# A change to a kernel

A Trainium2 kernel in raw Bass. Each change is traced through the code before it is run; then its result is given, and at the end why.

## The inputs

From the reference program:

~~~python
kernel_name = 'mk_xattn_ffn_d1_seqx_r8_6a6c9f'
~~~

The reference program's inputs, by name, type and shape:

~~~text
x: float32 [16, 256, 128]
ctx_1024: float32 [16, 1601, 128]
mask_BxS2_ik0: int32 [16, 1601]
L0_xattn_Wq: float32 [128, 128]
L0_xattn_bq: float32 [128]
L0_xattn_Wk: float32 [128, 128]
L0_xattn_bk: float32 [128]
L0_xattn_Wv: float32 [128, 128]
L0_xattn_bv: float32 [128]
L0_ffn_norm_scale: float32 [128]
L0_ffn_w_router: float32 [8, 128]
L0_ffn_w_up: float32 [8, 512, 128]
L0_ffn_w_down: float32 [8, 128, 256]
~~~

## The kernel

This version passes the check below. Parts that the changes do not touch are left out, as marked.

~~~python
from contextlib import ExitStack
import concourse.bass as bass
from concourse import mybir
F32 = mybir.dt.float32
F32R = mybir.dt.float32r
I32 = mybir.dt.int32
U32 = mybir.dt.uint32
ALU = mybir.AluOpType
ACT = mybir.ActivationFunctionType
AX = mybir.AxisListType
P = 128
LN_EPS = 1e-5
# ... lines 13 to 16 left out
BANK = 512
def wait(eng, sem, value):
    if not isinstance(value, int) or value > 0:
        eng.wait_ge(sem, value)
def xattn_moe(nc, x, ctx_rows, ctx_cols, mask, wq_t, wk_t, wv, bq, bk, bv, norm_scale, w_router_t,
              w_up_t, w_down_t, out):
    B, SQ, D = x.shape
    SK = ctx_rows.shape[1]
    E, _, H2 = w_up_t.shape
    H = H2 // 2
    QT = SQ // P
    UNITS = B * QT
# ... lines 29 to 37 left out
    SCALE = float(D) ** -0.5
    assert D == P and QT == 2 and B % 2 == 0 and B >= 6 and GROUPS == 4 and CW <= BANK and TAIL < P and HC == 2 and E == 8
    PAIRS = B // 2
    RING = 4
    TOP_K = 2
    FIRST_UNITS = UNITS * 3 // 4
    PHASES = 2
    NB = TOP_K * UNITS + E - 1
    FULL = TOP_K * FIRST_UNITS - E + 1
    COVERED = FULL + 2 * (E - 1) + 1
    SEGMENTS = 3 * E
    REGION = (UNITS + 1) * P
    ROWS = E * REGION + (E - 1) * P
    W = D + 2
    KEPT = 8
    FILLS = 2 * E - 1
    XR = 12
# ... lines 55 to 68 stand in the diff
    out_tiles = out.rearrange("b (p t) d -> p b t d", t=QT)
    rows_in = nc.dram_tensor("rows_in", [ROWS, W], F32, kind="Internal").ap()
    parts = nc.dram_tensor("parts", [TOP_K * TOK + FILLS * P, D], F32, kind="Internal").ap()
    part_tiles = parts[0:TOP_K * TOK].rearrange("(p u c) d -> p u c d", p=P, c=TOP_K)
    mbias_dram = nc.dram_tensor("mbias_dram", [B, SK], F32, kind="Internal").ap()
    st = ExitStack()
    with st:
        def sb(name, shape, dt=F32):
            return st.enter_context(nc.sbuf_tensor(name, shape, dt))
        def sem(name):
            return st.enter_context(nc.semaphore(name))
        wqt_sb = sb("wqt_sb", [P, D])
        wqk_sb = sb("wqk_sb", [P, D])
        side_sb = sb("side_sb", [P, 1])
        wqbk_rows = sb("wqbk_rows", [P, D + 1])
        xn1_wqbk = sb("xn1_wqbk", [P, QT, D + 1])
# ... lines 85 to 101 left out
        x_in = sb("x_in", [P, 2, QT, D])
        xn1 = sb("xn1", [P, 2, QT, D + 1])
# ... lines 104 to 111 left out
        qbk = sb("qbk", [P, 2, QT])
        st1 = sb("st1", [P, QT, 6])
        mv1 = sb("mv1", [P, QT, 2])
        ve1 = sb("ve1", [P, QT])
        rstd1 = sb("rstd1", [P, QT])
        attention = sb("attention", [P, max(SKE + 2 * SK + KT * P, ROOM * TOP_K * D)])
# ... lines 118 to 146 left out
        hot = sb("hot", [P, TOP_K, UNITS, E])
        both = sb("both", [P, UNITS, E], F32R)
        seen = sb("seen", [P, UNITS + 1, E], F32R)
        kept = sb("kept", [P, KEPT, TOP_K, W])
        base_all = sb("base_all", [P, UNITS, D])
        place = sb("place", [P, TOP_K, UNITS], I32)
        spot_k = sb("spot_k", [P, TOP_K, 2, E])
        place_f = sb("place_f", [P, TOP_K, 2])
        ones = sb("ones", [P, P])
        before = sb("before", [P, P])
# ... lines 157 to 160 left out
        limit_i = sb("limit_i", [P, E, UNITS], I32)
        limit = sb("limit", [P, E, UNITS])
        regions_i = sb("regions_i", [P, SEGMENTS + 1], I32)
        regions = sb("regions", [P, SEGMENTS + 1])
        count_i = sb("count_i", [P, NB], I32)
        count_f = sb("count_f", [P, NB])
        filled = sb("filled", [P, E, UNITS])
        reached = sb("reached", [P, 3, E])
        segments = sb("segments", [P, SEGMENTS])
        starts = sb("starts", [P, SEGMENTS + 1])
        begins = sb("begins", [P, SEGMENTS + 1])
        offsets = sb("offsets", [P, SEGMENTS + 1])
        jump = sb("jump", [P, SEGMENTS])
        past = sb("past", [P, max(FULL * E, (NB - FULL) * SEGMENTS)])
        turns = sb("turns", [P, FULL])
        owner_f = sb("owner_f", [P, FULL])
        start_f = sb("start_f", [P, FULL])
        ends_f = sb("ends_f", [P, PHASES, E])
        row_end = sb("row_end", [P, E], I32)
# ... lines 180 to 187 stand in the diff
        got = attention[:, 0:ROOM * TOP_K * D].rearrange("p (u c d) -> p u c d", u=ROOM, c=TOP_K)
        ps = st.enter_context(nc.psum_tensor("ps", [P, 8, BANK], F32))
        ps_scores = ps[:, 0:SCORE_CHUNKS, 0:CW]
        ps_turn = ps[:, 4:6, :]
        ps_o = ps[:, 6, :]
        ps_misc = ps[:, 7, :]
        RANK = 384
        s_consts_qk = sem("query_key_consts_loaded")
        s_consts = sem("other_consts_loaded")
        s_wdn = sem("down_weights_loaded")
        s_wup = sem("up_weights_loaded")
        s_wup_high = sem("up_weights_high")
        s_wup_low = sem("up_weights_low")
        s_mbias = [sem(f"mbias_loaded{j}") for j in range(2)]
# ... lines 202 to 209 left out
        s_stored = sem("stored")
# ... lines 211 to 214 left out
        s_got = [sem(f"parts_loaded{n}") for n in range(UNITS // CH)]
# ... lines 216 to 236 left out
        s_up = sem("up_ready")
# ... lines 238 to 246 left out
        s_xt_high = sem("block_turned_high")
# ... lines 248 to 274 left out
        s_xn2 = sem("xn2_ready")
        s_lg = sem("logits_read")
        s_top = sem("top_ready")
        s_sd = sem("sdiff_ready")
        s_topf = sem("top_f_ready")
        s_den = sem("den_ready")
        s_w1 = sem("gate1_ready")
        s_gates = sem("gates_ready")
        s_sg = sem("sg_ready")
        s_h = sem("h_ready")
        s_y2 = sem("block_result_ready")
        s_plan = sem("dispatch_step")
        s_place = sem("places_ready")
        s_hot = sem("choices_marked")
# ... lines 289 to 294 stand in the diff
        def is_unit(u):
            return not isinstance(u, int) or 0 <= u < UNITS
        def is_block(m):
            return not isinstance(m, int) or 0 <= m < NB
        def run(eng, slot, before_steps, step):
            for u in range(UNITS - 1):
                slot(u // 4, u % 4)
            before_steps()
            for m in range(NB + 3):
                step(m)
# ... lines 305 to 310 stand in the diff
        @block.sync
        def _(sp):
            def load(i, j):
                b = 2 * i + j
                wait(sp, s_xn1, b - 1)
                wait(sp, s_xb, b - 1)
                sp.dma_start(x_in[:, j], x_tiles[b]).then_inc(s_x[j], 16)
                wait(sp, s_ctxt_low, b)
                sp.dma_start(ctxt_in[:], ctx_cols[b]).then_inc(s_ctxt, 16)
                if isinstance(i, int) and b == 0:
                    sp.wait_ge(s_mstore, 16)
                wait(sp, s_max, QT * (b - 1))
                sp.dma_start(mbias[:, j, 0:SK], mbias_dram[b].partition_broadcast(P)).then_inc(s_mbias[j], 16)
                wait(sp, s_pv, QT * (b - 1))
# ... lines 325 to 327 left out
            def load_expert(e):
                wait(sp, s_wup_low, e)
                sp.dma_start(wup_in[:].unsqueeze(1), w_up_t[bass.ds(e, 1)].rearrange("e d h -> d e h")).then_inc(s_wup, 16)
# ... lines 331 to 335 left out
            load(0, 0)
            for dst, src in ((wv_sb[:], wv), (wr_in[:], w_router_t), (bv_rows[:], bv.partition_broadcast(P)),
                             (norm_col[:], norm_scale)):
                sp.dma_start(dst, src).then_inc(s_consts, 16)
            load(0, 1)
            load_expert(0)
            for b in range(2, B):
                load(b // 2, b % 2)
                if b % 2 == 1:
                    load_expert(b // 2)
            end_regs = [sp.alloc_register(f"row_end{e}") for e in range(E)]
            start_regs = [sp.alloc_register(f"start_row{k}") for k in range(CH)]
            def fill_rest():
                sp.wait_ge(s_filler, 2)
# ... lines 350 to 356 stand in the diff
            def scattered(units):
                for r in range(KEPT):
                    sp.wait_ge(s_scat[r], 16 * TOP_K * len(range(r, units, KEPT)))
            def load_block(m):
                k = m % CH
                if m == 0:
                    sp.wait_ge(s_owner, 1)
                    scattered(FIRST_UNITS)
# ... lines 365 to 370 stand in the diff
                sent(sp, m - XR)
                row = sp.snap(start_regs[k], min_val=0, max_val=ROWS - P)
                sp.dma_start(blk_x[:, m % XR], rows_in[bass.ds(row, P)]).then_inc(s_blk[m % XR], 16)
            def load_parts(u, n):
                done = COVERED if u < FIRST_UNITS else NB
                if u in (0, FIRST_UNITS):
                    for m in range(done - XR, done):
                        sent(sp, m)
                if u == 0:
                    sp.wait_ge(s_exp, UNITS)
# ... lines 381 to 405 stand in the diff
        def _(pool):
            def make_xb(i, j):
                b = 2 * i + j
                pool.wait_ge(s_x[j], 16 * (i + 1))
                wait(pool, s_base, QT * (b - 1))
                wait(pool, s_xn2, QT * (b - 1))
                for t in range(QT):
                    last = pool.tensor_tensor(x1[:, 2 * j + t], x_in[:, j, t], bv_rows[:], ALU.add)
                last.then_inc(s_xb, 1)
            def rstd_of_x(i, j):
                pool.wait_ge(s_ve1, 2 * i + j + 1)
                wait(pool, s_xn1, 2 * i + j)
                pool.tensor_tensor(rstd1[:], ve1[:], minus_half[:], ALU.pow).then_inc(s_rs1, 1)
            def slot_first(i, k):
# ... lines 420 to 426 left out
            def slot_second(i, k):
                u = 4 * i + k
                if is_unit(u - 1):
# ... lines 430 to 436 left out
                    pool.tensor_tensor(shift2[:, j], rstd2[:, j], minus_mean[:].broadcast_to([P, 2]), ALU.mult)
                    pool.tensor_tensor(scale2[:, j], rstd2[:, j, 0:1], ones[:, 0:1], ALU.add).then_inc(s_coef, 1)
            def count_batch(b):
                at = 2 * b
                us = slice(2 * b, 2 * b + 2)
                pool.wait_ge(s_hot, 2 * b + 2)
                pool.tensor_tensor(both[:, us], hot[:, 0, us], hot[:, 1, us], ALU.add).then_inc(s_both, 1)
                pool.wait_ge(s_both, b + 1)
                for n in range(2):
                    wait(pool, s_seen, 2 * b + n)
                    pool.tensor_tensor(seen[:, at + n + 1], seen[:, at + n].bitcast(F32), both[:, 2 * b + n].bitcast(F32),
                                       ALU.add).then_inc(s_seen, 1)
            def name_results(b):
                r = 2 * b % KEPT
                pool.wait_ge(s_xn2, 2 * b + 2)
                pool.iota(kept[:, r:r + 2, :, D].bitcast(I32), pattern=[[TOP_K, 2], [1, TOP_K]], base=2 * b * TOP_K,
                          channel_multiplier=TOP_K * UNITS).then_inc(s_ids, 1)
# ... lines 454 to 480 left out
            pool.memset(ones[:], 1.0).then_inc(s_tables, 1)
            pool.iota(count_i[:], pattern=[[1, NB]], base=0, channel_multiplier=0).then_inc(s_tables, 1)
            pool.iota(region_i[:], pattern=[[REGION // P, E]], base=0, channel_multiplier=0).then_inc(s_tables, 1)
            pool.iota(limit_i[:], pattern=[[REGION, E], [P, UNITS]], base=0, channel_multiplier=0).then_inc(s_tables, 1)
            pool.iota(regions_i[:, 0:SEGMENTS], pattern=[[0, 3], [REGION, E]], base=0,
                      channel_multiplier=0).then_inc(s_tables, 1)
            pool.iota(regions_i[:, SEGMENTS:SEGMENTS + 1], pattern=[[0, 1]], base=E * REGION,
                      channel_multiplier=0).then_inc(s_tables, 1)
            pool.memset(starts[:], 0.0).then_inc(s_tables, 1)
            pool.memset(begins[:], 0.0).then_inc(s_tables, 1)
# ... lines 491 to 494 left out
            pool.affine_select(out=before[:], in_=ones[:], compare_op=ALU.is_gt, fill=0.0, base=0,
                               pattern=[[1, P]], channel_multiplier=-1).then_inc(s_tables, 1)
            pool.tensor_copy(count_f[:], count_i[:]).then_inc(s_tables, 1)
            pool.tensor_copy(ones_r[:], ones[:]).then_inc(s_tables, 1)
            pool.tensor_copy(seen[:, 0], region_i[:]).then_inc(s_tables, 1)
            pool.tensor_copy(limit[:], limit_i[:]).then_inc(s_tables, 1)
            pool.tensor_copy(regions[:], regions_i[:]).then_inc(s_tables, 1)
# ... lines 502 to 505 left out
            def slot(u):
# ... lines 507 to 522 left out
            for u in range(UNITS - 1):
                slot(u)
            for u, m in enumerate(LATE_SLOTS):
                if m < 3:
                    slot(UNITS - 1 + u)
            for m in range(NB):
                if m + 3 in LATE_SLOTS:
                    slot(UNITS - 1 + LATE_SLOTS.index(m + 3))
                if m + 2 == LATE_SLOTS[3]:
                    name_results(B - 1)
                    for n in range(2):
                        scatter(TOP_K * (UNITS - 3) + n)
                if m == LAST_RANK:
                    for n in range(2 * TOP_K):
                        scatter(TOP_K * (UNITS - 2) + n)
                send_result(m)
        @block.scalar
        def _(act):
# ... lines 541 to 545 left out
            def prep_xt(i, j):
# ... lines 547 to 549 left out
                act.activation(xt_sb[:], ps_misc[:, 0:SQ], ACT.Copy).then_inc(s_xtc, 1)
            def norm_unit(u):
# ... lines 552 to 554 left out
                act.activation(kept[:, u % KEPT, :, 0:D], x1[:, u % RING:u % RING + 1].broadcast_to([P, TOP_K, D]),
                               ACT.Identity, bias=shift2[:, u % 2, 1:2], scale=rstd2[:, u % 2, 1:2]).then_inc(s_xn2, 1)
            def add_skip(u):
                act.activation(base_all[:, u], x1[:, u % RING], ACT.Identity, bias=shift2[:, u % 2, 0:1],
# ... lines 559 to 566 left out
            def slot(i, k):
# ... lines 568 to 574 left out
                if is_unit(u - 2):
                    act.wait_ge(s_rt, u - 1)
                    wait(act, s_logits, u - 3)
                    act.activation(xnt[:, k % 2], ps_misc[:, 0:P], ACT.Copy).then_inc(s_rtc, 1)
                    add_skip(u - 2)
                wait(act, s_pv, min(u, UNITS) if isinstance(u, int) else u)
                for g in range(GROUPS - 1):
                    if is_unit(u):
                        act.wait_ge(s_turned, GROUPS * u + g + 1)
                        act.activation(probs_t[:, g * BANK:(g + 1) * BANK], ps_turn[:, g % 2],
                                       ACT.Copy).then_inc(s_pt_act, 1)
# ... lines 586 to 589 left out
                if is_unit(u):
                    act.wait_ge(s_pv, u + 1)
                    wait(act, s_attn, u - 1)
                    act.activation(o_t[:, k % 2], ps_o[:, 0:P], ACT.Copy).then_inc(s_ot, 1)
# ... lines 594 to 599 left out
            def split_ctxt(i, j):
                b = 2 * i + j
                act.wait_ge(s_ctxt, 16 * (b + 1))
                wait(act, s_scores, QT * (b - 1))
                act.activation(ctxt_high[:, j, 0:SK], ctxt_in[:], ACT.Copy).then_inc(s_ctxt_high, 1)
            def split_up_weights(e):
                act.wait_ge(s_wup, 16 * (e + 1))
                if e == 0:
                    act.wait_ge(s_consts, N_CONSTS)
                act.activation(wup_high[:, bass.ds(e, 1)], wup_in[:].unsqueeze(1), ACT.Copy,
                               scale=norm_col[:]).then_inc(s_wup_high, 1)
            prep_xt(0, 0)
            split_ctxt(0, 0)
            exp_unit(0, 0)
# ... lines 614 to 628 stand in the diff
                    act.activation(hid_t[:, m % 2], ps[:, 4 + m % 2, 0:HC * P], ACT.Copy).then_inc(s_htc, 1)
                if is_block(m - 3):
                    n = m - 3
                    act.wait_ge(s_down, n + 1)
# ... lines 633 to 639 stand in the diff
                dve.memset(spare[:, n:n + 1], 0.0)
            def ln1_stats(i, j):
                dve.wait_ge(s_x[j], 16 * (i + 1))
                for t in range(QT):
                    last = dve.bn_stats(st1[:, t], x_in[:, j, t])
                last.then_inc(s_st1, 1)
            def ln1_moments(i, j):
                dve.wait_ge(s_st1, 2 * i + j + 1)
                take_waits(0)
                for t in range(QT):
                    last = dve.bn_aggr(mv1[:, t], st1[:, t])
                last.then_inc(s_mv1, 1)
            def ln1_var(i, j):
                dve.wait_ge(s_mv1, 2 * i + j + 1)
                dve.tensor_scalar(ve1[:], mv1[:, :, 1], LN_EPS, None, ALU.add).then_inc(s_ve1, 1)
            def ln1_norm(i, j):
# ... lines 656 to 658 left out
                for t in range(QT):
                    last = dve.tensor_scalar(xn1[:, j, t, 0:D], x_in[:, j, t], mv1[:, t, 0:1], rstd1[:, t:t + 1],
                                             ALU.subtract, ALU.mult)
                last.then_inc(s_xn1, 1)
            def prep_gt(i, j):
                b = 2 * i + j
                dve.wait_ge(s_gt, b + 1)
                wait(dve, s_scores, QT * (b - 1))
                dve.tensor_scalar(gt_high[:, j], ps_misc[:, 0:SQ], side_sb[:, 0:1], None, ALU.add).then_inc(s_gth, 1)
                dve.wait_ge(s_gth, b + 1)
                dve.scalar_tensor_tensor(gt_low[:, j], ps_misc[:, 0:SQ], side_sb[:, 0:1], gt_high[:, j].bitcast(F32),
                                         ALU.add, ALU.subtract).then_inc(s_gtc, 1)
            def query_bias(i, j):
                b = 2 * i + j
                dve.wait_ge(s_xn1, b + 1)
                wait(dve, s_ebias, QT * (b - 1))
                take_waits(5)
                for t in range(QT):
                    last = dve.tensor_tensor_reduce(out=xn1_wqbk[:, t], in0=xn1[:, j, t], in1=wqbk_rows[:], scale=1.0, scalar=0.0,
                                                    op0=ALU.mult, op1=ALU.add, accum_out=qbk[:, j, t:t + 1])
                last.then_inc(s_qbk, 1)
            def maximum(i, k):
# ... lines 681 to 686 left out
                dve.tensor_tensor_reduce(out=scores.rearrange("p (c w) -> p c w", c=SCORE_CHUNKS), in0=ps_scores,
                                         in1=mbias[:, j].rearrange("p (c w) -> p c w", c=SCORE_CHUNKS), scale=1.0,
                                         scalar=LOWEST, op0=ALU.add, op1=ALU.max,
                                         accum_out=smax[:, k:k + 1]).then_inc(s_max, 1)
            def bias_sum(i, k):
# ... lines 692 to 695 left out
                dve.tensor_scalar(smax2[:, k:k + 1], smax[:, k:k + 1], qbk[:, j, k % 2:k % 2 + 1], -SCALE, ALU.add,
                                  ALU.mult).then_inc(s_max2, 1)
            def bias(i, k):
                u = 4 * i + k
                dve.wait_ge(s_max2, u + 1)
                dve.scalar_tensor_tensor(ebias[:, k:k + 1], qbk[:, k // 2, k % 2:k % 2 + 1], SCALE, smax2[:, k:k + 1],
                                         ALU.mult, ALU.add).then_inc(s_ebias, 1)
# ... lines 703 to 707 left out
            def post(i, kk):
# ... lines 709 to 713 left out
                dve.scalar_tensor_tensor(x1[:, r], ps_o[:, 0:D], rsum[:, r:r + 1], x1[:, r], ALU.mult,
                                         ALU.add).then_inc(s_x1, 1)
# ... lines 716 to 724 left out
            def ln2_var(i, kk):
# ... lines 726 to 729 left out
                dve.scalar_tensor_tensor(ve2[:], ve_mul[:], mv2[:, 1:2], ve_add[:], ALU.mult, ALU.add).then_inc(s_ve2, 1)
                wait(dve, s_coef, u)
                dve.tensor_scalar(minus_mean[:], mv2[:, 0:1], -1.0, None, ALU.mult).then_inc(s_mm, 1)
# ... lines 733 to 740 left out
            def best_difference(i, kk):
                wait(dve, s_e2, 4 * i + kk)
                dve.tensor_tensor(sdiff[:], top[:, 1:2], top[:, 0:1], ALU.subtract).then_inc(s_sd, 1)
# ... lines 744 to 748 left out
            def gates_sum(i, kk):
                dve.wait_ge(s_e2, 4 * i + kk + 1)
                dve.tensor_scalar(den[:], e2[:, kk % 2], 1.0, None, ALU.add).then_inc(s_den, 1)
            def gates_hot(i, kk):
                u = 4 * i + kk
                dve.wait_ge(s_topf, u + 1)
                dve.tensor_tensor(hot[:, :, u], iota_f[:].unsqueeze(1).broadcast_to([P, TOP_K, E]),
                                  top_f[:, kk % 2].unsqueeze(2).broadcast_to([P, TOP_K, E]), ALU.is_equal).then_inc(s_hot, 1)
# ... lines 757 to 760 left out
            def gates_second(i, kk):
                dve.wait_ge(s_w1, 4 * i + kk + 1)
                w = unit_gates(i, kk)
                dve.tensor_tensor(w[:, 1:2], w[:, 0:1], e2[:, kk % 2], ALU.mult).then_inc(s_gates, 1)
            def split_ctxt(i, j):
                b = 2 * i + j
                dve.wait_ge(s_ctxt_high, b + 1)
                wait(dve, s_scores, QT * (b - 1))
                dve.tensor_tensor(ctxt_low[:, j, 0:SK], ctxt_in[:], ctxt_high[:, j, 0:SK].bitcast(F32),
                                  ALU.subtract).then_inc(s_ctxt_low, 1)
            def split_up_weights(e):
                dve.wait_ge(s_wup_high, e + 1)
                dve.scalar_tensor_tensor(wup_low[:, bass.ds(e, 1)], wup_in[:].unsqueeze(1), norm_col[:],
                                         wup_high[:, bass.ds(e, 1)].bitcast(F32), ALU.mult, ALU.subtract).then_inc(s_wup_low, 1)
# ... lines 775 to 780 left out
            def slot(i, k):
# ... lines 782 to 789 left out
                if k == (3 if i < PAIRS - 1 else 2) and is_unit(u):
# ... lines 791 to 832 left out
                if prep and is_unit(u - 3):
                    gates_second(i, k - 3)
                if is_unit(u - 2):
                    best_number(i, k - 2)
                if ln1:
                    ln1_norm(*ahead)
                if prep:
                    prep_gt(*nxt)
                if is_unit(u) and prep:
                    last_probs_t(i, k)
                if prep:
                    query_bias(*nxt)
                if u % 2 == 1 and u >= 5:
                    find_places((u - 5) // 2)
# ... lines 847 to 853 stand in the diff
            def ln1(i, j):
                ln1_stats(i, j)
                ln1_moments(i, j)
                ln1_var(i, j)
                ln1_norm(i, j)
            dve.wait_ge(s_wqk, 1)
            dve.tensor_copy(wqk_sb[:], ps_misc[:, 0:D])
            dve.tensor_copy(wqbk_rows[:], ps_misc[:, D:2 * D + 1])
            dve.tensor_copy(side_sb[:], ps_misc[:, 2 * D + 1:2 * D + 2]).then_inc(s_wqkc, 1)
            ln1(0, 0)
            dve.wait_ge(s_pad, 3)
            prep_gt(0, 0)
            dve.wait_ge(s_ones1, 1)
            query_bias(0, 0)
# ... lines 868 to 873 left out
            dve.tensor_scalar(wr_sb[:], wr_in[:], norm_col[:], None, ALU.mult).then_inc(s_wr, 1)
            planned = [0]
            def then(instruction):
                planned[0] += 1
                instruction.then_inc(s_plan, 1)
                dve.wait_ge(s_plan, planned[0])
            def find_places(b):
                us = slice(2 * b, 2 * b + 2)
                dve.wait_ge(s_rank, b + 1)
                if 2 * b + 2 in (FIRST_UNITS, UNITS):
                    g = 0 if 2 * b + 2 == FIRST_UNITS else 1
                    then(dve.tensor_copy(ends_f[:, g], ps_misc[:, RANK + 2 * E:RANK + 3 * E]))
                spots = ps_misc[:, RANK:RANK + 2 * E].rearrange("p (u e) -> p u e", u=2)
                dve.tensor_tensor(spot_k[:], hot[:, :, us], spots.unsqueeze(1).broadcast_to([P, TOP_K, 2, E]),
                                  ALU.mult).then_inc(s_spot, 1)
                dve.wait_ge(s_spot, b + 1)
                dve.tensor_reduce(place_f[:], spot_k[:], AX.X, ALU.add).then_inc(s_summed, 1)
                dve.wait_ge(s_summed, b + 1)
                dve.tensor_copy(place[:, :, us], place_f[:]).then_inc(s_place, 1)
            def reach(n, ends, units, first, compare):
                shape = [P, E, units]
                then(dve.tensor_tensor(filled[:, :, 0:units], ends.unsqueeze(2).broadcast_to(shape),
                                       limit[:, :, first:first + units], compare))
                return dve.tensor_reduce(reached[:, n], filled[:, :, 0:units], AX.X, ALU.add)
            def order_segments(n):
                then(dve.tensor_tensor_scan(begins[:, 1:n + 1], ones[:, 0:n], segments[:, 0:n], 0.0, ALU.mult, ALU.add))
                then(dve.tensor_tensor(offsets[:, 0:n + 1], starts[:, 0:n + 1], begins[:, 0:n + 1], ALU.subtract))
                then(dve.scalar_tensor_tensor(offsets[:, 0:n + 1], offsets[:, 0:n + 1], float(P), regions[:, 0:n + 1], ALU.mult,
                                              ALU.add))
                then(dve.tensor_tensor(jump[:, 0:n], offsets[:, 1:n + 1], offsets[:, 0:n], ALU.subtract))
            def table_full():
                dve.wait_ge(s_tables, 15)
                then(reach(0, ends_f[:, 0], FIRST_UNITS, 1, ALU.is_ge))
                then(reach(1, ends_f[:, 0], FIRST_UNITS, 0, ALU.is_gt))
                dve.tensor_copy(starts[:, E:SEGMENTS].rearrange("p (a e) -> p a e", e=E), reached[:, 0:2])
# ... lines 909 to 944 stand in the diff
                    dve.wait_ge(s_base, UNITS)
                us = slice(CH * n % ROOM, CH * n % ROOM + CH)
                dve.wait_ge(s_got[n], 16)
                dve.tensor_tensor(got[:, us, 0], got[:, us, 0], got[:, us, 1], ALU.add).then_inc(s_part, 1)
            def add_base(n):
                us = slice(CH * n % ROOM, CH * n % ROOM + CH)
                dve.wait_ge(s_part, n + 1)
# ... lines 952 to 959 stand in the diff
                                             ALU.mult).then_inc(s_sg, 1)
                    dve.wait_ge(s_sg, m + 1)
# ... lines 962 to 979 stand in the diff
        def _(pe):
            pe.wait_ge(s_consts_qk, N_CONSTS)
            pe.wait_ge(s_pad, 3)
            pe.wait_ge(s_ident, 1)
            def prep_xt(i, j, routed):
                b = 2 * i + j
                pe.wait_ge(s_xn1, b + 1)
                wait(pe, s_lg, routed)
                wait(pe, s_gtc, b)
                for t in range(QT):
                    last = pe.transpose(ps_misc[:, t * P:(t + 1) * P], xn1[:, j, t, 0:D], ident[:])
                last.then_inc(s_xt, 1)
            def prep_gt(i, j):
                b = 2 * i + j
                pe.wait_ge(s_xtc, b + 1)
                pe.matmul(ps_misc[:, 0:SQ], wqk_sb[:], xt_sb[:], start=True, stop=True).then_inc(s_gt, 1)
            def score(i, k):
# ... lines 997 to 1001 left out
                for c in range(SCORE_CHUNKS):
                    products = ((gt_high, ctxt_high), (gt_high, ctxt_low), (gt_low, ctxt_high))
                    for m, (queries, keys) in enumerate(products):
                        last = pe.matmul(ps_scores[:, c], queries[:, j, (k % 2) * P:(k % 2 + 1) * P],
                                         keys[:, j, c * CW:(c + 1) * CW], start=m == 0, stop=m == len(products) - 1)
                last.then_inc(s_scores, 1)
            def turn(i, k, g):
# ... lines 1009 to 1015 left out
                for t in range(4 * g, min(4 * g + 4, KT)):
                    n = batch_part(t)
                    last = pe.transpose(ps_turn[0:n, g % 2, (t - 4 * g) * P:(t - 4 * g + 1) * P],
                                        probs[:, k % 2, t * P:t * P + n], ident[:])
                last.then_inc(s_turned, 1)
            def times_ctx(i, k, g):
# ... lines 1022 to 1030 left out
                for t in range(4 * g, min(4 * g + 4, KT)):
                    n = batch_part(t)
                    last = pe.matmul(ps_o[:, 0:P], ctx_sb[0:n, j, t], probs_t[0:n, t * P:(t + 1) * P],
                                     start=t == 0, stop=t == KT - 1)
                if g == GROUPS - 1:
                    last.then_inc(s_pv, 1)
# ... lines 1037 to 1039 left out
            def slot(i, k):
# ... lines 1041 to 1077 left out
            pe.matmul(ps_misc[:, D:2 * D], bk_col[:].broadcast_to([P, P]), wqt_sb[:], start=True, stop=True)
            pe.matmul(ps_misc[:, 2 * D:2 * D + 1], bq_col[:].broadcast_to([P, P]), bk_col[:], start=True, stop=True)
# ... lines 1080 to 1086 left out
            def rank_batch(b):
# ... lines 1088 to 1091 left out
                pe.wait_ge(s_lg, min(2 * b + 4, UNITS))
                spots = ps_misc[:, RANK:RANK + 2 * E]
                pe.matmul(spots, before_r[:], both[:, 2 * b:2 * b + 2].rearrange("p u e -> p (u e)"), start=True, stop=False)
                last = pe.matmul(spots, ones_r[:], seen[:, at:at + 2].rearrange("p u e -> p (u e)"), start=False, stop=True)
                if 2 * b + 2 in (FIRST_UNITS, UNITS):
                    last = pe.matmul(ps_misc[:, RANK + 2 * E:RANK + 3 * E], ones_r[:], seen[:, at + 2], start=True, stop=True)
                last.then_inc(s_rank, 1)
            def turn_block(m):
                pe.wait_ge(s_blk[m % XR], 16 * (m // XR + 1))
                wait(pe, s_xt_low, m)
                pe.transpose(ps[:, 0, 0:P], blk_x[:, m % XR, 0:D], ident[:]).then_inc(s_bxt, 1)
            owner_regs = [pe.alloc_register(f"owner{k}") for k in range(2 * CH)]
            def load_owners(m):
                n = min(CH, NB - m)
                k = m % (2 * CH)
                pe.load(owner_regs[k:k + n], owner[0:1, m:m + n])
            def expert(m):
                return pe.snap(owner_regs[m % (2 * CH)], min_val=0, max_val=E - 1)
# ... lines 1110 to 1129 stand in the diff
                        pe.wait_ge(s_pt_dve, UNITS)
                        pe.wait_ge(s_pt_act, 3 * UNITS)
                    wait(pe, s_htc, m - 3)
                    for c in range(HC):
                        last = pe.transpose(ps[:, 4 + m % 2, c * P:(c + 1) * P], hid[:, m % 2, c * P:(c + 1) * P], ident[:])
                    last.then_inc(s_ht, 1)
                if is_block(m - 3):
                    e = expert(m - 3)
                    pe.wait_ge(s_htc, m - 2)
                    if m == 3:
                        pe.wait_ge(s_x1, UNITS)
                    wait(pe, s_y2, m - 4)
                    for c in range(HC):
                        last = pe.matmul(ps[:, (1, 6)[m % 2], 0:D], hid_t[:, (m - 3) % 2, c * P:(c + 1) * P],
                                         wdn_sb[:, bass.ds(e, 1), c].rearrange("p a d -> p (a d)"),
                                         start=c == 0, stop=c == HC - 1)
                    last.then_inc(s_down, 1)
                if m == LAST_RANK:
                    rank_batch(B - 1)
            def before_steps():
                pe.wait_ge(s_wdn, 16 * E)
                pe.wait_ge(s_wup_low, E)
# ... lines 1152 to 1158 stand in the diff
    import numpy as np
    import concourse.bacc as bacc
    from concourse.bass_utils import run_bass_kernel_spmd
    def turned(a, *axes):
        return np.ascontiguousarray(np.asarray(a).transpose(*axes))
    arrays = {
        "x": np.ascontiguousarray(x),
        "ctx_rows": np.ascontiguousarray(ctx_1024),
        "ctx_cols": turned(ctx_1024, 0, 2, 1),
        "mask": np.ascontiguousarray(mask_BxS2_ik0),
        "wq_t": turned(L0_xattn_Wq, 1, 0),
        "wk_t": turned(L0_xattn_Wk, 1, 0),
        "wv": np.ascontiguousarray(L0_xattn_Wv),
        "bq": np.asarray(L0_xattn_bq).reshape(-1, 1),
# ... lines 1173 to 1185 left out
~~~

## The check

Each version is built for the chip and then run in the instruction-level simulator with its race detector on. The run must end, and the outputs must be finite and agree with the reference within bounds. A version can fail by a data race, a semaphore race, a deadlock, NaN or inf, wrong values, a read of memory that it has not written, or a refusal by the build. The simulator fills memory that was never written with NaN and refuses most reads of bytes that still belong to an earlier tile. The race detector takes semaphore waits and drains, with what follows from them, as order. Queue order serves between TensorE's matmuls and transposes, except in the row-tile case below; on another engine it does not order a compute instruction's write after an earlier compute instruction's read, whatever the distance. It also counts as data races, when nothing orders them, two engines on one PSUM bank and 32-partition quadrant, reads included; two matmuls from different row tiles of one tiling mode into one bank and quadrant; and two Pool instructions in which different Q7 cores both read or both write the same 16 partitions, the cores being counted from each operand's start partition. A wait on an engine's compute instruction covers its earlier compute instructions. Most reads of SBUF or PSUM bytes last written under another tensor's name are refused, padding included.

## Change 1, to the kernel above

~~~diff
--- before.py
+++ after.py
@@ -55,14 +55,14 @@
     YR = 6
     ROOM = 24
     CH = 4
-    LATE_SLOTS = [0, 2, 5, 8]
-    LAST_RANK = 11
+    LATE_SLOTS = [0, 2, 6, 9]
+    LAST_RANK = 12
+    TABLE_STEP = LAST_RANK + 3
+    AHEAD = 2
     FILL_LOAD = FULL - E - 4
-    PART_LOAD = COVERED + 8
     SUM_STEP = COVERED + 10
     SUMMED_EARLY = 2
-    STORED_EARLY = SUMMED_EARLY // 2
-    assert E == PAIRS and FIRST_UNITS % 4 == 0 and FIRST_UNITS <= ROOM and PART_LOAD + FIRST_UNITS // CH <= NB
+    assert E == PAIRS and FIRST_UNITS % 4 == 0 and FIRST_UNITS <= ROOM
     def batch_part(t):
         return P if t < KT - 1 else TAIL
     x_tiles = x.rearrange("b (p t) d -> b p t d", t=QT)
@@ -180,8 +180,8 @@
         owner = sb("owner", [P, NB], I32)
         start_row = sb("start_row", [P, NB], I32)
         blk_x = sb("blk_x", [P, XR, W])
-        xt_high = sb("xt_high", [P, 2, P], F32R)
-        xt_low = sb("xt_low", [P, 2, P], F32R)
+        xt_high = sb("xt_high", [P, AHEAD + 1, P], F32R)
+        xt_low = sb("xt_low", [P, AHEAD + 1, P], F32R)
         inner = mbias[:].rearrange("p a n -> p (a n)")[:, YR * D:YR * D + 4 * 2 * H].rearrange("p (s j h) -> p s j h", s=4, j=2)
         th, sg, hid, hid_t = inner[:, 0], inner[:, 1], inner[:, 2], inner[:, 3]
         blk_y = mbias[:].rearrange("p a n -> p (a n)")[:, 0:YR * D].rearrange("p (j d) -> p j d", j=YR)
@@ -289,6 +289,7 @@
         s_spot = sem("spots_marked")
         s_summed = sem("spots_summed")
         s_owner = sem("owners_ready")
+        s_ends = sem("row_ends_ready")
         s_part = sem("choices_summed")
         s_final = sem("result_ready")
         block = st.enter_context(nc.Block())
@@ -305,6 +306,11 @@
                 if m in LATE_SLOTS:
                     u = UNITS - 1 + LATE_SLOTS.index(m)
                     slot(u // 4, u % 4)
+        def store(eng, n):
+            eng.wait_ge(s_final, n + 1)
+            us = slice(CH * n, CH * n + CH)
+            eng.dma_start(out_tiles[:, CH * n // QT:CH * (n + 1) // QT],
+                          base_all[:, us].rearrange("p (b t) d -> p b t d", t=QT)).then_inc(s_stored, 16)
         def sent(eng, m):
             if m >= 0:
                 eng.wait_ge(s_sent[m % XR], 16 * (m // XR + 1))
@@ -350,7 +356,7 @@
                 sp.dma_start(rows_in[E * REGION:ROWS].rearrange("(n p) w -> p n w", p=P), filler[:, E:FILLS]).then_inc(s_fill, 16)
             def fill_end(e):
                 if e == 0:
-                    sp.wait_ge(s_owner, 2)
+                    sp.wait_ge(s_ends, 1)
                     sp.load(end_regs, row_end[0:1])
                 row = sp.snap(end_regs[e], min_val=0, max_val=E * REGION - P)
                 sp.dma_start(rows_in[bass.ds(row, P)], filler[:, e]).then_inc(s_fill, 16)
@@ -365,6 +371,8 @@
                 if m == FULL:
                     sp.wait_ge(s_fill, 16 * (E + 1))
                     scattered(UNITS)
+                if m == FULL:
+                    sp.wait_ge(s_owner, PHASES)
                 if k == 0 or m == FULL:
                     n = min(CH - k, (FULL if m < FULL else NB) - m)
                     sp.load(start_regs[k:k + n], start_row[0:1, m:m + n])
@@ -381,25 +389,15 @@
                     sp.wait_ge(s_pv, UNITS)
                 wait(sp, s_final, -(-(u + n - ROOM) // CH))
                 sp.dma_start(got[:, u % ROOM:u % ROOM + n], part_tiles[:, u:u + n]).then_inc(s_got[u // CH], 16)
-            def store(n):
-                sp.wait_ge(s_final, n + 1)
-                us = slice(CH * n, CH * n + CH)
-                sp.dma_start(out_tiles[:, CH * n // QT:CH * (n + 1) // QT],
-                             base_all[:, us].rearrange("p (b t) d -> p b t d", t=QT)).then_inc(s_stored, 16)
             fill_rest()
             for m in range(NB):
                 load_block(m)
                 if FILL_LOAD <= m < FILL_LOAD + E:
                     fill_end(m - FILL_LOAD)
-                n = m - PART_LOAD
-                if 0 <= n < FIRST_UNITS // CH:
-                    load_parts(CH * n, CH)
-            for n in range(STORED_EARLY):
-                store(n)
-            for u in range(FIRST_UNITS, UNITS, CH):
+            for u in range(0, UNITS, CH):
                 load_parts(u, CH)
-            for n in range(STORED_EARLY, UNITS // CH):
-                store(n)
+            for n in range(FIRST_UNITS // CH, UNITS // CH):
+                store(sp, n)
             sp.wait_ge(s_stored, 16 * UNITS // CH)
         N_CONSTS = 4 * 16
         @block.gpsimd
@@ -614,15 +612,18 @@
             split_ctxt(0, 1)
             def block_xt(m):
                 act.wait_ge(s_bxt, m + 1)
-                wait(act, s_up, m - 1)
-                act.activation(xt_high[:, m % 2], ps[:, 0, 0:P], ACT.Copy).then_inc(s_xt_high, 1)
+                wait(act, s_up, m - AHEAD)
+                act.activation(xt_high[:, m % (AHEAD + 1)], ps[:, 0, 0:P], ACT.Copy).then_inc(s_xt_high, 1)
+            def before_steps():
+                for m in range(AHEAD):
+                    block_xt(m)
             def step(m):
-                if is_block(m + 1):
-                    block_xt(m + 1)
                 if is_block(m):
                     act.wait_ge(s_up, m + 1)
                     wait(act, s_sg, m - 1)
                     act.activation(th[:, m % 2], ps[:, 2 + m % 2, H:H2], ACT.Tanh, scale=0.5).then_inc(s_th, 1)
+                if is_block(m + AHEAD):
+                    block_xt(m + AHEAD)
                 if is_block(m - 2):
                     act.wait_ge(s_ht, m - 1)
                     wait(act, s_down, m - 3)
@@ -633,7 +634,9 @@
                     sent(act, n - YR)
                     act.activation(blk_y[:, n % YR], ps[:, (1, 6)[m % 2], 0:D], ACT.Copy,
                                    scale=blk_x[:, n % XR, D + 1:D + 2]).then_inc(s_y2, 1)
-            run(act, slot, lambda: block_xt(0), step)
+            run(act, slot, before_steps, step)
+            for n in range(FIRST_UNITS // CH):
+                store(act, n)
         @block.vector
         def _(dve):
             def take_waits(n):
@@ -847,7 +850,7 @@
                 if u == FIRST_UNITS + 4:
                     table_full()
                 if u == FIRST_UNITS + 5:
-                    table_rows(0, FULL, E)
+                    table_rows()
             dve.wait_ge(s_mask, 16)
             dve.tensor_scalar(mbias_rows, mask_i, 0, MASKED, ALU.is_equal, ALU.mult).then_inc(s_mrows, 1)
             dve.wait_ge(s_iota, 1)
@@ -909,36 +912,54 @@
                 dve.tensor_tensor(segments[:, E:2 * E], reached[:, 1], reached[:, 0], ALU.subtract)
                 then(dve.tensor_copy(segments[:, 0:E], reached[:, 0]))
                 order_segments(E)
-            def table_all():
-                dve.tensor_copy(row_end[:], ends_f[:, 1])
-                then(reach(2, ends_f[:, 1], UNITS, 0, ALU.is_gt))
-                then(dve.tensor_tensor(segments[:, 2 * E:SEGMENTS], reached[:, 2], reached[:, 1], ALU.subtract))
-                order_segments(SEGMENTS)
-            def table_owners(first, end, n):
-                js = end - first
-                passed = past[:, 0:js * n].rearrange("p (j s) -> p j s", s=n)
-                then(dve.tensor_tensor(passed, begins[:, 1:n + 1].unsqueeze(1).broadcast_to([P, js, n]),
-                                       count_f[:, first:end].unsqueeze(2).broadcast_to([P, js, n]), ALU.is_le))
-                then(dve.tensor_reduce(owner_f[:, 0:js], passed, AX.X, ALU.add))
-                if n > E:
+            def table_rows():
+                passed = past[:, 0:FULL * E].rearrange("p (j s) -> p j s", s=E)
+                then(dve.tensor_tensor(passed, begins[:, 1:E + 1].unsqueeze(1).broadcast_to([P, FULL, E]),
+                                       count_f[:, 0:FULL].unsqueeze(2).broadcast_to([P, FULL, E]), ALU.is_le))
+                then(dve.tensor_reduce(owner_f[:], passed, AX.X, ALU.add))
+                dve.tensor_scalar(owner[:, 0:FULL], owner_f[:], E - 1.0, None, ALU.min)
+                then(dve.tensor_tensor(passed, passed, jump[:, 0:E].unsqueeze(1).broadcast_to([P, FULL, E]), ALU.mult))
+                then(dve.tensor_reduce(start_f[:], passed, AX.X, ALU.add))
+                dve.scalar_tensor_tensor(start_row[:, 0:FULL], count_f[:, 0:FULL], float(P), start_f[:], ALU.mult,
+                                         ALU.add).then_inc(s_owner, 1)
+            def table_rest(n):
+                js = NB - FULL
+                passed = past[:, 0:js * SEGMENTS].rearrange("p (j s) -> p j s", s=SEGMENTS)
+                if n == 0:
+                    dve.tensor_copy(row_end[:], ends_f[:, 1]).then_inc(s_ends, 1)
+                    then(dve.tensor_tensor(filled[:], ends_f[:, 1].unsqueeze(2).broadcast_to([P, E, UNITS]), limit[:], ALU.is_gt))
+                if n == 1:
+                    then(dve.tensor_reduce(reached[:, 2], filled[:], AX.X, ALU.add))
+                if n == 2:
+                    then(dve.tensor_tensor(segments[:, 2 * E:SEGMENTS], reached[:, 2], reached[:, 1], ALU.subtract))
+                    then(dve.tensor_tensor_scan(begins[:, 1:SEGMENTS + 1], ones[:, 0:SEGMENTS], segments[:], 0.0, ALU.mult, ALU.add))
+                if n == 3:
+                    then(dve.tensor_tensor(offsets[:], starts[:], begins[:], ALU.subtract))
+                    then(dve.scalar_tensor_tensor(offsets[:], offsets[:], float(P), regions[:], ALU.mult, ALU.add))
+                if n == 4:
+                    then(dve.tensor_tensor(jump[:], offsets[:, 1:SEGMENTS + 1], offsets[:, 0:SEGMENTS], ALU.subtract))
+                if n == 5:
+                    then(dve.tensor_tensor(passed, begins[:, 1:SEGMENTS + 1].unsqueeze(1).broadcast_to([P, js, SEGMENTS]),
+                                           count_f[:, FULL:NB].unsqueeze(2).broadcast_to([P, js, SEGMENTS]), ALU.is_le))
+                if n == 7:
+                    then(dve.tensor_reduce(owner_f[:, 0:js], passed, AX.X, ALU.add))
+                if n == 8:
                     then(dve.tensor_tensor(turns[:, 0:js], passed[:, :, E - 1], passed[:, :, 2 * E - 1], ALU.add))
                     then(dve.scalar_tensor_tensor(owner_f[:, 0:js], turns[:, 0:js], -float(E), owner_f[:, 0:js], ALU.mult,
                                                   ALU.add))
-                dve.tensor_scalar(owner[:, first:end], owner_f[:, 0:js], E - 1.0, None, ALU.min)
-            def table_starts(first, end, n):
-                js = end - first
-                passed = past[:, 0:js * n].rearrange("p (j s) -> p j s", s=n)
-                then(dve.tensor_tensor(passed, passed, jump[:, 0:n].unsqueeze(1).broadcast_to([P, js, n]), ALU.mult))
-                then(dve.tensor_reduce(start_f[:, 0:js], passed, AX.X, ALU.add))
-                dve.scalar_tensor_tensor(start_row[:, first:end], count_f[:, first:end], float(P), start_f[:, 0:js], ALU.mult,
-                                         ALU.add).then_inc(s_owner, 1)
-            def table_rows(first, end, n):
-                table_owners(first, end, n)
-                table_starts(first, end, n)
+                if n == 9:
+                    dve.tensor_scalar(owner[:, FULL:NB], owner_f[:, 0:js], E - 1.0, None, ALU.min)
+                if n == 10:
+                    then(dve.tensor_tensor(passed, passed, jump[:].unsqueeze(1).broadcast_to([P, js, SEGMENTS]), ALU.mult))
+                if n == 12:
+                    then(dve.tensor_reduce(start_f[:, 0:js], passed, AX.X, ALU.add))
+                if n == 13:
+                    dve.scalar_tensor_tensor(start_row[:, FULL:NB], count_f[:, FULL:NB], float(P), start_f[:, 0:js], ALU.mult,
+                                             ALU.add).then_inc(s_owner, 1)
             def split_block(m):
                 dve.wait_ge(s_xt_high, m + 1)
-                wait(dve, s_up, m - 1)
-                dve.tensor_tensor(xt_low[:, m % 2], ps[:, 0, 0:P], xt_high[:, m % 2].bitcast(F32),
+                wait(dve, s_up, m - AHEAD)
+                dve.tensor_tensor(xt_low[:, m % (AHEAD + 1)], ps[:, 0, 0:P], xt_high[:, m % (AHEAD + 1)].bitcast(F32),
                                   ALU.subtract).then_inc(s_xt_low, 1)
             def sum_choices(n):
                 if n == 0:
@@ -952,8 +973,6 @@
                 dve.tensor_tensor(base_all[:, CH * n:CH * n + CH], base_all[:, CH * n:CH * n + CH], got[:, us, 0],
                                   ALU.add).then_inc(s_final, 1)
             def step(m):
-                if is_block(m + 1):
-                    split_block(m + 1)
                 if is_block(m):
                     dve.wait_ge(s_th, m + 1)
                     dve.scalar_tensor_tensor(sg[:, m % 2], th[:, m % 2], 1.0, ps[:, 2 + m % 2, H:H2], ALU.add,
@@ -962,18 +981,18 @@
                     wait(dve, s_ht, m - 1)
                     dve.scalar_tensor_tensor(hid[:, m % 2], sg[:, m % 2], 0.5, ps[:, 2 + m % 2, 0:H], ALU.mult,
                                              ALU.mult).then_inc(s_h, 1)
+                if is_block(m + AHEAD):
+                    split_block(m + AHEAD)
                 if m == LAST_RANK + 1:
                     find_places(B - 1)
-                if m == LAST_RANK + 3:
-                    table_all()
-                if m == LAST_RANK + 5:
-                    table_owners(FULL, NB, SEGMENTS)
-                if m == LAST_RANK + 6:
-                    table_starts(FULL, NB, SEGMENTS)
+                table_rest(m - TABLE_STEP)
                 n = m - SUM_STEP
                 if 0 <= n < 2 * SUMMED_EARLY and n % 2 == 0:
                     (sum_choices, add_base)[n // 2 % 2](n // 4)
-            run(dve, slot, lambda: split_block(0), step)
+            def before_steps():
+                for m in range(AHEAD):
+                    split_block(m)
+            run(dve, slot, before_steps, step)
             for n in range(SUMMED_EARLY, 2 * (UNITS // CH)):
                 (sum_choices, add_base)[n % 2](n // 2)
         @block.tensor
@@ -1110,20 +1129,20 @@
             def step(m):
                 if m == FULL - CH - 1:
                     pe.wait_ge(s_owner, PHASES)
-                if is_block(m + 1):
-                    turn_block(m + 1)
                 if is_block(m):
                     e = expert(m)
                     pe.wait_ge(s_xt_low, m + 1)
                     wait(pe, s_h, m - 1)
                     products = ((xt_high, wup_high), (xt_high, wup_low), (xt_low, wup_high))
                     for n, (rows, weights) in enumerate(products):
-                        last = pe.matmul(ps[:, 2 + m % 2], rows[:, m % 2],
+                        last = pe.matmul(ps[:, 2 + m % 2], rows[:, m % (AHEAD + 1)],
                                          weights[:, bass.ds(e, 1)].rearrange("p a h -> p (a h)"), start=n == 0,
                                          stop=n == len(products) - 1)
                     last.then_inc(s_up, 1)
                     if m % CH == CH - 1 and is_block(m + 1):
                         load_owners(m + 1)
+                if is_block(m + AHEAD):
+                    turn_block(m + AHEAD)
                 if is_block(m - 2):
                     pe.wait_ge(s_h, m - 1)
                     if m == 2:
@@ -1152,7 +1171,8 @@
                 pe.wait_ge(s_max, UNITS)
                 pe.wait_ge(s_owner, 1)
                 load_owners(0)
-                turn_block(0)
+                for m in range(AHEAD):
+                    turn_block(m)
             run(pe, slot, before_steps, step)
 def kernel(x, ctx_1024, mask_BxS2_ik0, L0_xattn_Wq, L0_xattn_bq, L0_xattn_Wk, L0_xattn_bk, L0_xattn_Wv,
            L0_xattn_bv, L0_ffn_norm_scale, L0_ffn_w_router, L0_ffn_w_up, L0_ffn_w_down):
~~~

### Trace

1. Hunks in order.
 - Constants: `LATE_SLOTS` [0,2,6,9], `LAST_RANK` 12, new `TABLE_STEP`, `AHEAD`; `PART_LOAD` and `STORED_EARLY` go.
 - `xt_high`, `xt_low` get 3 slots.
 - New semaphore `s_ends`.
 - `store` becomes shared and takes an engine.
 - SP: `fill_end` waits on `s_ends`; block FULL waits on `s_owner`; all `load_parts` follow the block loop; SP stores only the last groups.
 - ACT: two blocks prefetched, tanh before `block_xt`, early stores at the end.
 - DVE: second table cut into `table_rest(n)`; split two ahead.
 - PE: turn two ahead, after the up matmuls, with slot m%3.

2. Sizes. E == 8 == PAIRS gives B=16, UNITS=32, FIRST_UNITS=24, NB=71, FULL=41, COVERED=56, SUM_STEP=66, FILL_LOAD=29, TABLE_STEP=15. Steps run 0..73. The two tensors grow by 512 bytes per partition each; the total cannot be formed from the printed lines, and the growth is small.

3. Does the three-slot ring protect xt? Block m writes slot m%3, last used by block m-3. `wait(act, s_up, m - AHEAD)` asks for m-2 increments, so up(m-3) is complete. For m=2 it asks 0, a fresh slot; m=3 asks 1, so up(0) has read slot 0; m=70 asks 68, so up(67) is done. DVE has the same wait. PE reads slot m%3 after `s_xt_low` >= m+1, and DVE waited `s_xt_high`, so both halves exist.

4. PSUM bank 0 is still a single buffer. turn(m) waits `s_xt_low` >= m, so split(m-1) has read it, and split had waited for the ACT copy of the same block. ACT's next read needs `s_bxt`, hence the transpose, hence the DVE read. The Trainium skill's PSUM page makes even two reads of one bank and quadrant collide; here ACT, then DVE, then PE is a semaphore chain.

5. Can the reordered steps deadlock? At the start PE issues turn(0), and turn(1) needs split(0); ACT runs block_xt(0), block_xt(1), DVE split(0), split(1) in their own `before_steps`, none of which asks for a later PE instruction. Step 0: up(0) needs split(0); turn(2) needs split(1), already in `before_steps`.
 Middle, m=20: PE up(20) needs split(20) from DVE step 18 and `s_h` 19 from step 18; turn(22) needs split(21), DVE step 19. ACT th(20) needs up(20); block_xt(22) needs turn(22). DVE hid(20) waits `s_ht` 19, the transposes of hid(18) in PE step 20, which need `s_h` 19 and follow turn(22). PE needs only DVE step 19 for that, so no cycle.
 Last: m=68 turns block 70; m=69 turns nothing by `is_block`. Closed.

6. Banks 2 and 3: up(m) waits `s_h` m-1, so hid(m-2) has read; hid(m-2) followed `s_th`, so ACT has read too. Moving tanh ahead of `block_xt` leaves these waits intact. Banks 4/5 and 1/6 keep `s_htc`, `s_y2` and their m==2 and m==3 waits; slots 31 and 32 still come after steps 0 and 2, before those waits.

7. Later slots against Pool. Its loop puts slot 33 before send 3 (3+3=6), slot 34 before send 6 (6+3=9), names at m=7 (7+2=9). At step 9, turn(11) needs blk_x load 11, with no `sent` wait below 12; y2(6) needs sent(0). Pool has sent 0..5 by then. At m=12 Pool waits for the last places, from DVE step 13. Up to that point turn(15) needs sent(3) and y2(10) needs sent(4); Pool has sent through 11. No cycle. The bodies of the slots are partly left out, so their inner waits are not judged beyond this.

8. Rank and table order. PE ranks at step 12, three after slot 34 as before; DVE runs `find_places(B - 1)` at step 13, where `ends_f[:, 1]` is written under `then`. `table_rest` begins at step 15 with n=0 and ends at step 28 with n=13.

9. Does splitting lose a dependency on DVE? The Trainium skill's VectorE page says its drain does not make same-engine read-after-write safe, so each pair needs a wait.
 - n=0 writes `filled` under `then`; n=1 reads it and writes `reached[:, 2]` under `then`.
 - n=2 makes `segments`, then the scan of `begins`; n=3 `offsets` twice; n=4 `jump`; n=5 `passed`; n=7 `owner_f`; n=8 `turns` and `owner_f`, all under `then`.
 - n=9 reads `owner_f` into `owner`; n=10 rewrites `passed` after waits on its readers; n=12 writes `start_f` under `then`; n=13 reads it.
 Write after read: the unwaited phase-0 instruction reading `start_f` precedes many later waited instructions, which cover it. `jump`, `begins` and `past` had waited readers. `planned[0]` counts across steps in issue order, so interleaved calls keep the right value.

10. Are values equal? `reach(2, ..., UNITS, 0, is_gt)` equals the n=0/n=1 pair over all of `limit`. `starts[:]` has 25 columns: 24 hold counts or the memset zero, the last the zero. `past` holds max(328, 720); js=30, 30*24=720 fits. `table_rows()` is the old call with FULL and E.

11. Consumers of the table. `s_owner` reaches 2 at n=13, and that later increment covers the `owner` write at n=9. PE waits for 2 at step 36; `load_owners(40)` in step 39, the first to span column 41, is after it. SP waits 2 at m=41 before `sp.load(... m:m+n)` of 41..43; m=40 loads only min(4, 1)=1 column. Step 28 precedes both needs: SP's load 41 asks sent(29), and the early wait hinders no DVE step through 28.

12. `s_ends`: does the earlier fill race? Its increment sits on the `row_end` copy, and SP waits before `sp.load`. First use is m=29, after sent(17), so step 15 is long reachable. The fill covers rows from the final count onward inside a region with P spare rows; scatters write below the count, and first-phase full blocks read below it. `s_fill` still reaches 16*9 before block 41, as fills end at m=36.

13. Parts. At DVE step 66 `sum_choices(0)` waits `s_got[0]`. SP now issues it after load 70, which needs sent(58), y2 at step 61: reachable while DVE sits after split(68). `load_parts(0)` then asks sent 44..55, already met. For u=24, `s_final` must be 1: step 68 does `add_base(0)` from `s_got[0]` alone. Its sent(59..70) waits need ACT step 73 and DVE step 70, after both early sums. u=28 asks 2; group 1 was loaded earlier. Room slots 0..7 are therefore consumed before reuse.

14. Stores. ACT stores groups 0..5, SP 6 and 7, once each, after `s_final` n+1, and `add_base(n)` is the last write of those rows. ACT reaches its stores after y2(70), so SP's sent(70) does not depend on them. Does sharing `s_stored` race? The only printed wait is 128, exactly all eight DMAs times 16, so no subset meets it. A DMA issued from ACT is ordinary HWDGE.

15. Weighing. The riskiest new access is the ring of xt with one PSUM bank behind it; `s_up` at m-2 and `s_xt_low` at m close it. The second risk, the table spread over 14 steps, closes by `then` and by the step-36 and m=41 waits. No fault was found in the printed lines; the remaining doubt is in omitted slot bodies. The forecast is a pass.

Verdict before the run: it passes the check (chance of passing: 88 in 100).

### Result

The version passed the check. It also gave the right result on a Trainium2 chip.

## Why change 1 passed

A near version deadlocked:

~~~text
DeadlockException: Deadlock detected!
simulate(): machine quiescent with 6 timeline(s) still parked — deadlock:
  Core 0: DVE waits for PE, PE waits for DVE.
  Core 0: DVE is stuck at I-5798 (EventSemaphore, just before kernel.py:714): attn_ready (Sem173) is 31 and must be >= 32. PE I-8643 (Matmult, kernel.py:1074) would add 1, but comes 6 instructions after I-11511, where PE is stuck.
  Core 0: PE is stuck at I-11511 (FusedRegOps, just before kernel.py:1159): x1_ready (Sem207) is 31 and must be >= 32. DVE I-5799 (TensorScalarPtr, kernel.py:714) would add 1, but comes 1 instruction after I-5798, where DVE is stuck.
[cut]
~~~

From that version to this one:

~~~diff
--- before.py
+++ after.py
@@ -56,5 +56,5 @@
     ROOM = 24
     CH = 4
-    LATE_SLOTS = [0, 3, 6, 9]
+    LATE_SLOTS = [0, 2, 6, 9]
     LAST_RANK = 12
     TABLE_STEP = LAST_RANK + 3
@@ -290,4 +290,5 @@
         s_summed = sem("spots_summed")
         s_owner = sem("owners_ready")
+        s_ends = sem("row_ends_ready")
         s_part = sem("choices_summed")
         s_final = sem("result_ready")
@@ -356,5 +357,5 @@
             def fill_end(e):
                 if e == 0:
-                    sp.wait_ge(s_owner, 2)
+                    sp.wait_ge(s_ends, 1)
                     sp.load(end_regs, row_end[0:1])
                 row = sp.snap(end_regs[e], min_val=0, max_val=E * REGION - P)
@@ -371,4 +372,6 @@
                     sp.wait_ge(s_fill, 16 * (E + 1))
                     scattered(UNITS)
+                if m == FULL:
+                    sp.wait_ge(s_owner, PHASES)
                 if k == 0 or m == FULL:
                     n = min(CH - k, (FULL if m < FULL else NB) - m)
@@ -924,5 +927,5 @@
                 passed = past[:, 0:js * SEGMENTS].rearrange("p (j s) -> p j s", s=SEGMENTS)
                 if n == 0:
-                    dve.tensor_copy(row_end[:], ends_f[:, 1])
+                    dve.tensor_copy(row_end[:], ends_f[:, 1]).then_inc(s_ends, 1)
                     then(dve.tensor_tensor(filled[:], ends_f[:, 1].unsqueeze(2).broadcast_to([P, E, UNITS]), limit[:], ALU.is_gt))
                 if n == 1:
~~~

The easiest place to break is the second entry of `LATE_SLOTS`. In `run`, `step(m)` goes first and the late slot after it, so an entry of 2 issues slot 32 between PE steps 2 and 3. In PE step 3, `if m == 3: pe.wait_ge(s_x1, UNITS)` needs 32 increments before the down matmul.

The near version has `[0, 3, 6, 9]`, which puts slot 32 after step 3. The message shows the cycle. PE is stuck at I-11511 with x1_ready at 31. The missing increment is DVE I-5799, one instruction behind I-5798, where DVE waits for attn_ready 32. PE I-8643 would give that, but comes after I-11511 on PE. The slot body is left out; the message places I-8643 there by its position.

`LATE_SLOTS = [0, 2, 6, 9]` therefore holds: slot 32's PE work precedes the wait. The deciding rule comes from code and message together: an engine's in-order wait cannot be met by work that depends on a later instruction of the same engine. The kernel before the change also had 2 there. The moves from 5 and 8 to 6 and 9 lie beyond that wait. The result reports a right answer on the chip too.

The trace in hindsight. The forecast was right. Step 6 closed the cycle in the message, in one clause: slot 32 comes after step 2 and so before the `m == 3` wait on `s_x1`. Read in turn, the clause "slots 31 and 32 still come after steps 0 and 2, before those waits" holds: slot 31 precedes the `m == 2` waits, and slot 32, which follows step 2, precedes the `m == 3` wait. Step 15 ranked the xt ring as riskiest; the near run broke at the slot order. Step 7 rested partly on left-out slot bodies, as it said. The pass settles that doubt for the simulator, and the chip result was right.

To carry over. When late slots are moved among pipelined steps, place each slot against every one-time wait in those steps, and check that no engine waits for a count which work later on its own queue must first enable.
